# A change to a kernel

A Trainium2 kernel in raw Bass. Each change is traced through the code before it is run; then its result is given, and at the end why.

## The inputs

From the reference program:

~~~python
kernel_name = 'mk_hybrid_d2_jaxref_r8_e9aa1a'
~~~

The reference program's inputs, by name, type and shape:

~~~text
L0_attn_a_x: float32 [8, 512, 128]
L0_attn_a_Wq: float32 [128, 128]
L0_attn_a_bq: float32 [128]
L0_attn_a_Wk: float32 [128, 128]
L0_attn_a_bk: float32 [128]
L0_attn_a_Wv: float32 [128, 128]
L0_attn_a_bv: float32 [128]
L0_attn_a_Wo: float32 [128, 128]
L0_attn_a_bo: float32 [128]
L0_attn_b_W_qkv: float32 [128, 384]
L0_attn_b_u_qkv: float32 [384]
L0_attn_b_sigma_qkv: float32 [1]
L0_attn_b_W_proj: float32 [128, 128]
L0_attn_b_u_proj: float32 [128]
L0_attn_b_sigma_proj: float32 [1]
L0_ffn_Wr: float32 [128, 8]
L0_ffn_W1: float32 [8, 128, 512]
L0_ffn_W2: float32 [8, 512, 128]
L1_attn_a_norm1_w: float32 [128]
L1_attn_a_norm2_w: float32 [128]
L1_attn_a_g_wq: float32 [128, 128]
L1_attn_a_g_kv_down: float32 [128, 32]
L1_attn_a_g_k_up: float32 [32, 32]
L1_attn_a_g_v_up: float32 [32, 32]
L1_attn_a_g_wo: float32 [128, 128]
L1_attn_a_l_wq: float32 [128, 128]
L1_attn_a_l_wk: float32 [128, 32]
L1_attn_a_l_wv: float32 [128, 32]
L1_attn_a_l_wo: float32 [128, 128]
L1_attn_b_Wu: float32 [256, 128]
L1_attn_b_bu: float32 [256]
L1_attn_b_Wv: float32 [256, 128]
L1_attn_b_bv: float32 [256]
L1_attn_b_Wo: float32 [128, 256]
L1_attn_b_bo: float32 [128]
L1_attn_b_zero: float32 [8, 1]
L1_attn_b_pos: float32 [8, 255]
L1_ffn_qweights: int32 [6, 128, 128]
L1_ffn_scales: float32 [6, 128, 8]
L1_ffn_biases: float32 [6, 128]
L1_ffn_lora_a: float32 [6, 32, 128]
L1_ffn_lora_b: float32 [6, 128, 32]
L1_ffn_ln_gamma: float32 [3, 128]
L1_ffn_ln_beta: float32 [3, 128]
~~~

## The kernel

This version passes the check below. Parts that the changes do not touch are left out, as marked.

~~~python
from contextlib import ExitStack
import numpy as np
import concourse.bass as bass
from concourse import mybir
F32 = mybir.dt.float32
BF16 = mybir.dt.bfloat16
FP16 = mybir.dt.float16
I32 = mybir.dt.int32
U32 = mybir.dt.uint32
ALU = mybir.AluOpType
ACT = mybir.ActivationFunctionType
AX = mybir.AxisListType
P = 128
B, S = 8, 512
T = S // P
NT = B * T
H, HD = 16, 8
# ... lines 18 to 26 left out
        self.sem, self.per, self.lead = sem, per, lead
    def at(self, n, c=None):
        c = self.per if c is None else c
        return n * self.per + (self.lead * self.per + c)
class Waited:
    sems = {}
def hold(eng, sem, value):
    eng.wait_ge(sem, value)
    if not isinstance(value, int):
        eng.sem_inc(Waited.sems[str(eng.engine)], 1)
# ... lines 37 to 39 left out
    def at(self, n, p, c=None):
        c = self.per if c is None else c
        return n * (self.per // 2) + (self.lead * self.per + c - p * (self.per // 2))
class Stage:
# ... lines 44 to 50 left out
    def sb(self, name, shape, dt):
        return self.ctx.enter_context(self.nc.sbuf_tensor(f"{self.name}_{name}", shape, dt))
    def counter(self, name, per=1, lead=0):
        self.sems.append(self.ctx.enter_context(self.nc.semaphore(f"{self.name}_{name}")))
        s = Signal(self.sems[-1], per, lead)
        if lead:
            self.credits.append(s)
        return s
# ... lines 59 to 61 left out
        for sem in s.sems if lead else []:
# ... lines 63 to 65 left out
        for sem in self.sems:
# ... lines 67 to 71 left out
    def credit(self, eng):
        for s in self.credits:
            eng.sem_inc(s.sem, s.lead * s.per)
# ... lines 75 to 84 left out
def tiles(n):
    return bass.ds(n * T, T)
class Steps:
    def __init__(self, eng, counted, n):
        self.eng, self.counted, self.n, self.c = eng, counted, n, 0
    def did(self, ins):
        ins.then_inc(self.counted.sem, 1)
        self.c += 1
# ... lines 93 to 96 left out
class Norm:
    PER = {"layer": 2, "rms": 4, "layer_rms": 4}
    def __init__(self, st, res, eps, kind, second=None, second_steps=0, keep=None, out=None):
        self.res, self.eps, self.kind, self.second, self.also_read = res, eps, kind, second, None
        self.sums = st.sb("bn", [P, 2, T, 6], F32)
        self.mv = st.sb("mv", [P, 2, T, 2], F32)
        self.power_in = st.sb("power_in", [P, 2, T], F32)
        self.ms = st.sb("ms", [P, T], F32)
        self.minus_half = st.sb("minus_half", [P, T], F32)
        self.rstd = st.sb("rstd", [P, 2, T], F32)
        self.factor = st.sb("factor", [P, 2, T], F32)
        self.out = st.sb("normed", [P, 2, T, P], F32) if keep is None and out is None else out
# ... lines 109 to 112 left out
        self.half_set = st.counter("half_set", 1)
        self.normed = st.counter("normed", 1, 2)
        self.normed2 = st.counter("normed2", 1, 2) if kind == "layer_rms" else self.normed
    def stats(self, dve, n, p):
        steps = Steps(dve, self.stats_done, n)
        for j in range(T):
            ins = dve.bn_stats(self.sums[:, p, j, :], self.res[:, bass.ds(n * T + j, 1), :].rearrange("p a b -> p (a b)"))
        steps.did(ins)
        steps.settle()
        for j in range(T):
            ins = dve.bn_aggr(self.mv[:, p, j, :], self.sums[:, p, j, :])
        steps.did(ins)
        steps.end()
    def setup(self, pool):
        pool.memset(self.minus_half[:, :], -0.5).then_inc(self.half_set.sem, 1)
        hold(pool, self.half_set.sem, 1)
    def powers(self, pool, n, p):
# ... lines 130 to 155 left out
    def apply(self, dve, n, p, free, free_at):
# ... lines 157 to 178 left out
        self.norm, self.k, self.bank = norm, k, turned_bank
        self.xT = st.sb("xT", [P, 2, S], F32)
        self.turned = st.counter("turned", 1, 2)
# ... lines 182 to 198 left out
def linear_attention(nc, k):
    with Stage(nc, "lin") as st:
        norm = Norm(st, k.x, 1e-5, "layer")
        bank = [k.ps[:, i, :] for i in range(8)]
# ... lines 203 to 231 left out
        block = st.block()
        @block.sync
        def _(sp):
            st.credit(sp)
        @block.gpsimd
        def _(pool):
            norm.setup(pool)
            for p in range(2):
                pool.memset(vone[:, p, :, P:QUOT], 1.0).then_inc(ones_set.sem, 1)
            walk(pool, lambda n, p: norm.powers(pool, n, p), lambda n, p: None)
# ... lines 242 to 265 left out
        def _(pe):
# ... lines 267 to 275 left out
            def sums(n, p):
# ... lines 277 to 371 left out
ROW = P + 2
# ... lines 373 to 387 left out
def experts(nc, k, io, name):
    earlier, k.expert_layers = k.expert_layers, k.expert_layers + 1
    with Stage(nc, name) as st:
        row = st.sb("row", [P, 2, T, 2, ROW], F32)
        norm = Norm(st, k.x, 1e-5, "layer")
        bank = [k.ps[:, i, :] for i in range(8)]
# ... lines 394 to 440 left out
        norm.also_read = copied
# ... lines 442 to 450 left out
        turned, rT_ready = st.counter("rows_turned"), st.counter("rT_ready", 1, 2)
# ... lines 452 to 456 left out
        block = st.block()
# ... lines 458 to 568 left out
        def _(pe):
# ... lines 570 to 576 left out
            def rank(n, p):
                pe.wait_ge(routed.sem, routed.at(n, TAKEN))
                pe.matmul(ps_rank, k.before, taken[:, :, :], start=True, stop=True)
                for d in range(1, T + 1):
                    ins = pe.matmul(ps_rank[:, d:T + 1, :], k.onesb, taken[:, 0:T + 1 - d, :], start=False, stop=True,
                                    skip_group_check=True)
# ... lines 583 to 587 left out
            def turn(g, u):
# ... lines 589 to 591 left out
                pe.transpose(ps_turn[u % 2][:, 0:P], rows_in[:, u % RING, 0:P], k.ident).then_inc(turned.sem, 1)
# ... lines 593 to 611 left out
        def _(dve):
            def front(n, p):
                feed.vector(dve, n, p)
            def route(n, p):
# ... lines 616 to 626 left out
                dve.tensor_tensor(gap[:, :], best[:, :, 1], best[:, :, 0], ALU.subtract).then_inc(gap_ready.sem, 1)
# ... lines 628 to 685 left out
            def copy_rows(g, u):
                dve.wait_ge(turned.sem, turned.at(step(g, u)))
# ... lines 688 to 703 left out
def grouped_project(nc, k, name, scratch, stacks, W, rope, norm_of, h):
    HEADS = H + KVH
    with Stage(nc, name) as st:
        norm = norm_of(st)
        bank = [k.ps[:, i, :] for i in range(8)]
# ... lines 709 to 735 left out
        block = st.block()
        at = 2 * rope * 4 * T
# ... lines 738 to 759 left out
        def _(pool):
            norm.setup(pool)
            def back(n, p):
# ... lines 763 to 773 left out
                if h is not None:
                    x = k.x[:, tiles(n), :]
                    pool.tensor_tensor(x, x, h[:, tiles(n), :], ALU.add).then_inc(added.sem, 1)
# ... lines 777 to 780 left out
        def _(act):
            def turned_x(n, p):
                feed.scalar(act, n, p, qkv_ready, qkv_ready.at(n - 2))
            def copies(n, p):
                act.wait_ge(qkv_ready.sem, qkv_ready.at(n))
                act.wait_ge(vec.sem, vec.at(n - 2))
                act.activation(qk[:, p, :, :], ps_qkv[:, :, 0:HEADS * HD], ACT.Copy).then_inc(copied.sem, 1)
                act.wait_ge(sent.sems[p], sent.at(n - 2, p))
                act.activation(v[:, p, :, :], ps_qkv[:, :, HEADS * HD:QKV], ACT.Copy).then_inc(copied.sem, 1)
# ... lines 790 to 796 left out
            def high_parts(n, p):
                for which in range(2):
# ... lines 799 to 801 left out
                    act.activation(parts[:, p, 0, :], ps_turned[which][0:rows, :], ACT.Copy).then_inc(high.sem, 1)
# ... lines 803 to 838 left out
        def _(dve):
            def low_parts(n, p):
                for which in range(2):
# ... lines 842 to 844 left out
                    dve.tensor_tensor(parts[:, p, 1, :], ps_turned[which][0:rows, :], parts[:, p, 0, :], ALU.subtract).then_inc(low.sem, 1)
# ... lines 846 to 881 left out
def grouped_attention(nc, k):
    with Stage(nc, "state") as outer:
        h = outer.sb("h", [P, NT + T, P], F32)
        def latent_norm(st):
            def second(steps, pool, p):
                steps.did(pool.tensor_scalar(norm.ms[:, :], norm.ms[:, :], 1e-6, None, ALU.add))
                steps.settle()
                steps.did(pool.tensor_tensor(norm.factor[:, p, :], norm.ms[:, :], norm.minus_half[:, :], ALU.pow))
# ... lines 890 to 908 left out
        block = st.block()
        @block.gpsimd
        def _(pool):
            pool.memset(h[:, NT:NT + T, :], 0.0).then_inc(cleared.sem, 1)
            hold(pool, cleared.sem, 1)
# ... lines 914 to 924 left out
class Stacks:
# ... lines 926 to 931 left out
    def fill(self, eng, k, filled):
        free = P - self.used
        kw = self.kv_heads * S
        for p in range(2):
            zeros = k.zero_row.bitcast(self.dt)
            eng.dma_start(self.q[self.used:P, p, :, :].rearrange("p h t -> p (h t)"), zeros.to_broadcast([free, H * S])).then_inc(filled.sem, 16)
# ... lines 938 to 940 left out
            for a, b, row in rows:
                eng.dma_start(self.k[a:b, p, :, :].rearrange("p h t -> p (h t)"), row[:, 0:kw].to_broadcast([b - a, kw])).then_inc(filled.sem, 16)
            eng.dma_start(self.vpad[:, p, :, :, :].rearrange("p t h c -> p (t h c)"),
                          k.pad_row.to_broadcast([P, T * H * 32])).then_inc(filled.sem, 16)
        return 16 * 2 * (2 + len(rows))
def soft_project(nc, k, scratch, stacks):
    with Stage(nc, "sproj") as st:
        norm = Norm(st, k.x, 1e-5, "layer")
        bank = [k.ps[:, i, :] for i in range(8)]
# ... lines 950 to 963 left out
        block = st.block()
# ... lines 965 to 981 left out
        def _(pool):
            norm.setup(pool)
            def front(n, p):
                norm.powers(pool, n + 1, 1 - p)
                hold(pool, sent.sems[p], sent.at(n - 2, p))
                for which in range(2):
                    hold(pool, middle.sem, middle.at(n, which + 1))
                    pool.tensor_tensor(parts[:, p, which, 2, :], rest[:, which, :], parts[:, p, which, 1, :], ALU.subtract).then_inc(low.sem, 1)
            norm.powers(pool, 0, 0)
            walk(pool, front, lambda n, p: None)
        @block.scalar
        def _(act):
            fills = stacks.fill(act, k, filled)
            def back(n, p):
                act.wait_ge(sent.sems[p], sent.at(n - 2, p))
                for which in range(2):
                    act.wait_ge(qk_ready.sem, qk_ready.at(n, which + 1))
                    act.activation(parts[:, p, which, 0, :], ps_qk[which], ACT.Copy).then_inc(high.sem, 1)
                act.wait_ge(v_ready.sem, v_ready.at(n))
                act.activation(v[:, p, :, :], ps_v.rearrange("p (a b) -> p a b", a=T), ACT.Copy).then_inc(v_copied.sem, 1)
                for which in range(2):
                    act.wait_ge(rest_ready.sem, rest_ready.at(n, which + 1))
                    act.activation(parts[:, p, which, 1, :], rest[:, which, :], ACT.Copy).then_inc(middle.sem, 1)
            walk(act, lambda n, p: feed.scalar(act, n, p, v_ready, v_ready.at(n - 2)), back)
            act.wait_ge(filled.sem, fills)
        @block.tensor
        def _(pe):
            def front(n, p):
                feed.tensor(pe, n, p)
                pe.wait_ge(feed.xT_ready.sem, feed.xT_ready.at(n))
                for which in range(2):
                    pe.wait_ge(rest_ready.sem, rest_ready.at(n - 1, which + 1))
                    pe.matmul(ps_qk[which], k.Wqkv_s[:, which * P:(which + 1) * P], feed.xT[:, p, :],
                              start=True, stop=True).then_inc(qk_ready.sem, 1)
                pe.wait_ge(v_copied.sem, v_copied.at(n - 1))
                for j in range(T):
                    ins = pe.matmul(ps_v[:, j * P:(j + 1) * P], feed.xT[:, p, j * P:(j + 1) * P], k.Wqkv_s[:, 2 * P:3 * P],
                                    start=True, stop=True)
                ins.then_inc(v_ready.sem, 1)
            walk(pe, front, lambda n, p: None)
        @block.vector
        def _(dve):
            def back(n, p):
                dve.wait_ge(low.sem, low.at(n - 1))
                for which in range(2):
                    dve.wait_ge(high.sem, high.at(n, which + 1))
                    dve.tensor_tensor(rest[:, which, :], ps_qk[which], parts[:, p, which, 0, :], ALU.subtract).then_inc(rest_ready.sem, 1)
            norm.stats(dve, 0, 0)
            walk(dve, lambda n, p: feed.vector(dve, n, p), back)
# ... lines 1031 to 1034 left out
def attend(nc, k, name, scratch, stacks, Wo, guard, local, add_to):
# ... lines 1036 to 1040 left out
    scale = float(np.float32(HD) ** np.float32(-0.5))
# ... lines 1042 to 1048 left out
    HALF = H // 2
    LATER = 4 if guard else 5
    with Stage(nc, name) as st:
        ring = [k.ps[:, 3 * r:3 * r + 3, :].rearrange("p b f -> p (b f)") for r in range(2)]
        exp_ring = [ring[0], ring[0]] if guard else ring
        sums = [k.ps[:, 6, :], k.ps[:, 7, :]]
# ... lines 1055 to 1087 left out
        block = st.block()
        def batches(eng, body, end=None):
# ... lines 1090 to 1099 left out
        def _(sp):
            st.credit(sp)
            def load(n, p, half=None):
# ... lines 1103 to 1106 left out
                for row, first, count in q_rows:
                    sp.dma_start(qst[HD * row:HD * (row + count), p, heads, :], q[HD * first:HD * (first + count), heads, :]).then_inc(sem, 16)
                for row, part in k_rows:
                    khs = heads if kvh == H else slice(0, kvh)
                    sp.dma_start(kst[HD * row:HD * row + HD, p, khs, :], kk[HD * part:HD * part + HD, khs, :]).then_inc(sem, 16)
# ... lines 1112 to 1141 left out
        def _(pool):
            def body(n, p, first, last):
                hold(pool, loaded[0].sems[p], loaded[0].at(n, p))
                hold(pool, pv_done.sem, pv_done.at(n - 2))
                for group in range(4):
                    at = 16 * (group % 2)
                    src = v[:, p, :, 32 * group:32 * group + 32] if kvh == H else v[:, p, :, :]
                    pool.tensor_copy(vpad[:, p, :, 4 * group:4 * group + 4, at:at + HD],
                                     src.rearrange("p t (g e) -> p t g e", g=4)).then_inc(v_padded.sem, 1)
            batches(pool, body)
        @block.scalar
        def _(act):
            def copy_quotients(n):
                act.wait_ge(q_turned.sem, q_turned.at(n))
                act.wait_ge(out_ready.sem, out_ready.at(n - 1))
                act.activation(aT[:, :], sums[0], ACT.Copy).then_inc(a_ready.sem, 1)
            def drain(n, which):
                act.wait_ge(pv_done.sem, pv_done.at(n, 2 * which + 2))
                act.activation(summed[:, which, :], sums[which], ACT.Copy).then_inc(drained.sem, 1)
            def body(n, p, first, last):
                for i in range(H):
# ... lines 1163 to 1167 left out
                    act.activation(dst, src[:, 0:width], ACT.Exp, scale=scale).then_inc(exp_done.sem, 1)
# ... lines 1169 to 1175 left out
        def _(pe):
            def first_scores(n, p, h):
# ... lines 1178 to 1182 left out
                for bank, tiles_here in enumerate(CAUSAL_Q):
                    pe.wait_ge(max_done.sem, max_done.at(n, 3 * (h - 1) + bank + 1))
# ... lines 1185 to 1263 left out
        def _(dve):
            def maximum(n, h):
                for bank, tiles_here in enumerate(CAUSAL_Q):
                    dve.wait_ge(s_ready.sem, s_ready.at(n, 3 * h + bank + 1))
# ... lines 1268 to 1281 left out
            def copy_maxima(n):
                dve.wait_ge(m_turned.sem, m_turned.at(n))
                dve.wait_ge(m_stored.sem, m_stored.at(n - 1))
                dve.tensor_copy(mT[:, :], turned_max[0:3 * H, 0:S]).then_inc(m_copied.sem, 1)
# ... lines 1286 to 1301 left out
            def keep(n, i):
# ... lines 1303 to 1311 left out
                dve.tensor_tensor(these, these, mask[:, 0:w].unsqueeze(1).to_broadcast([P, blocks, w]), ALU.mult).then_inc(kept.sem, 1)
                b = 1 if local else 2
                dve.tensor_tensor(rest, rest, mask[:, 0:P].unsqueeze(1).to_broadcast([P, b, P]), ALU.mult).then_inc(kept.sem, 1)
            def body(n, p, first, last):
                for i in range(H):
# ... lines 1317 to 1321 left out
                    if i == 0 and not first:
                        divide(n - 1)
                    if i == 3 and not first:
# ... lines 1325 to 1341 left out
def soft_attention(nc, k):
    scratch = Scratch(nc, "soft", BF16, 3, H)
    def add_to(dve, n, product):
        x = k.x[:, tiles(n), :].rearrange("p a b -> p (a b)")
        yield dve.tensor_tensor(x, product, x, ALU.add)
    with Stage(nc, "stacks") as outer:
        stacks = Stacks(outer, 3, H, BF16)
# ... lines 1349 to 1493 stand in the diff
        minus_one = st.sb("minus_one", [P, T], F32)
        def rms_factor(steps, pool, p):
            ms = norm.ms[:, :]
            steps.did(pool.tensor_tensor(ms, ms, half[:, :], ALU.pow))
# ... lines 1498 to 1500 left out
            steps.did(pool.tensor_tensor(norm.factor[:, p, :], ms, minus_one[:, :], ALU.pow))
        norm = Norm(st, k.x, 1e-5, "layer_rms", rms_factor, 3)
        bank = [k.ps[:, i, :] for i in range(8)]
        feed = Feed(st, k, norm, bank[0])
        ps_uv, ps_out = bank[1:5], bank[5:7]
        vT = st.sb("vT", [P, FEAT, B, S], F32)
        uT = st.sb("uT", [P, 2, FEAT, S], F32)
        mixed = st.sb("mixed", [P, FEAT, S], F32)
        gated = st.sb("gated", [P, 2, FEAT, S], F32)
# ... lines 1510 to 1516 left out
        x_added = st.counter("x_added", 1, 2)
        norm.also_read = shortcut
        block = st.block()
# ... lines 1520 to 1526 left out
        def _(sp):
            st.credit(sp)
        @block.gpsimd
        def _(pool):
            norm.setup(pool)
            pool.memset(half[:, :], 0.5)
            pool.memset(minus_one[:, :], -1.0).then_inc(exps.sem, 1)
            hold(pool, exps.sem, 1)
            def back(n, p):
                hold(pool, norm.normed.sem, norm.normed.at(n))
                x = k.x[:, n * T:(n + 1) * T, :]
                pool.tensor_tensor(x, x, norm.out[:, p, :, :], ALU.add).then_inc(shortcut.sem, 1)
            batches(lambda n, p: norm.powers(pool, n, p), back)
        @block.scalar
        def _(act):
            def front(n, p):
                feed.scalar(act, n, p, uv_ready, uv_ready.at(n - 2))
                for c in range(2 * FEAT):
                    act.wait_ge(uv_ready.sem, uv_ready.at(n, c + 1))
                    if c == 0:
                        act.wait_ge(gated_ready.sem, gated_ready.at(n - 2))
                    to = uT[:, p, c, :] if c < FEAT else vT[:, c - FEAT, n, :]
                    act.activation(to, ps_uv[c], ACT.Silu, bias=k.buv[:, c:c + 1]).then_inc(silu_ready.sem, 1)
            batches(front, lambda n, p: None)
        @block.tensor
        def _(pe):
# ... lines 1553 to 1558 left out
            def back(n, p):
                pe.wait_ge(gated_ready.sem, gated_ready.at(n))
                pe.wait_ge(x_added.sem, x_added.at(n - 2))
# ... lines 1562 to 1569 left out
        def _(dve):
            counts = [0] * FEAT
            def did(c, ins):
                ins.then_inc(taps[c].sem, 1)
                counts[c] += 1
            def add(n, p):
# ... lines 1576 to 1578 left out
                dve.tensor_tensor(x, ps_out[p], x, ALU.add).then_inc(x_added.sem, 1)
            def back(n, p):
                dve.wait_ge(silu_ready.sem, silu_ready.at(n))
                dve.wait_ge(gated_ready.sem, gated_ready.at(n - 1))
                for lag in range(n + 1):
                    for c in range(FEAT):
                        scale = k.coef[:, c * B + lag:c * B + lag + 1]
# ... lines 1586 to 1613 left out
ROWP = {"bkv": (0, 2 * P), "bo": (2 * P, P), "b_first": (3 * P, 3 * P), "bto": (6 * P, P)}
# ... lines 1615 to 1618 left out
def setup(nc, k, ctx, io):
    def sb(name, shape, dt):
        return ctx.enter_context(nc.sbuf_tensor(name, shape, dt))
    k.x = sb("x", [P, NT + 2 * T, P], F32)
    k.ps = ctx.enter_context(nc.psum_tensor("ps", [P, 8, 512], F32))
# ... lines 1624 to 1626 left out
    k.onesb = sb("onesb", [P, P], BF16)[:, :]
    k.causal_q = sb("causal_q", [P, P], BF16)[:, :]
    k.causal_k = sb("causal_k", [P, P], BF16)[:, :]
    k.before = sb("before", [P, P], BF16)[:, :]
# ... lines 1631 to 1639 left out
    k.lin = sb("lin", [P, 6, P], F32)
# ... lines 1641 to 1667 left out
    k.gamma = w["gamma"]
    k.beta = w["beta"]
    k.b_second = w["b_second"]
# ... lines 1671 to 1678 left out
    k.ident = w["ident"]
# ... lines 1680 to 1687 left out
    k.b_first_rows = r["b_first"]
    k.bto_rows = r["bto"]
    with Stage(nc, "setup") as st:
        p32 = st.sb("p32", [32, 12 * P + P + 64], F32)
        lora_a = p32[:, 0:6 * P].rearrange("r (l i) -> r l i", l=6)
        lora_bT = p32[:, 6 * P:12 * P].rearrange("r (l i) -> r l i", l=6)
        downT, up = p32[:, 12 * P:13 * P], p32[:, 13 * P:13 * P + 64]
# ... lines 1695 to 1700 stand in the diff
        v2 = st.sb("v2", [P, 2], F32)
        vn = st.sb("vn", [P, 2], F32)
        rv = st.sb("rv", [P, 2], F32)
        wv = st.sb("wv", [P, 4], F32)
# ... lines 1705 to 1709 left out
        sigma = st.sb("sigma", [P, 2], F32)
        rsig = st.sb("rsig", [P, 2], F32)
        minus_half = st.sb("minus_half", [P, 2], F32)
        wkv = k.ps[:, 7, 0:64]
# ... lines 1714 to 1719 stand in the diff
        consts = st.counter("consts", 1)
        pool_done = st.counter("pool_powers", 1)
        vec = st.counter("vec", 1)
        ten = st.counter("products", 1)
        block = st.block()
        @block.sync
        def _(sp):
            sp.dma_start(row[:, :], io["rows"]).then_inc(row_loaded.sem, 16)
            sp.dma_start(pack[:, :], io["pack"]).then_inc(loaded.sem, 16)
            sp.dma_start(p32[:, :], io["p32"]).then_inc(loaded.sem, 16)
            sp.dma_start(q[:, :, :], io["qweights"].rearrange("l o i -> o l i")).then_inc(loaded.sem, 16)
            for tile, name in ((k.identb, "identb"), (k.onesb, "onesb"), (k.causal_q, "causal_q"),
                               (k.causal_k, "causal_k"), (k.before, "before")):
                sp.dma_start(tile, io[name].bitcast(BF16)).then_inc(loaded.sem, 16)
            xv = io["x"].rearrange("n (j p) f -> p (n j) f", p=P)
            for h in range(4):
                sp.dma_start(k.x[:, 8 * h:8 * h + 8, :], xv[:, 8 * h:8 * h + 8, :]).then_inc(x_loaded.sem, 16)
            hold(sp, loaded.sem, 16 * 8)
            hold(sp, x_loaded.sem, 16 * 4)
        @block.gpsimd
        def _(pool):
            pool.memset(k.x[:, NT:NT + 2 * T, :], 0.0).then_inc(consts.sem, 1)
            pool.memset(minus_half[:, :], -0.5).then_inc(consts.sem, 1)
            pool.memset(rows[:, :], 0.0).then_inc(rows_clear.sem, 1)
            hold(pool, split.sem, 1)
            pool.tensor_tensor(rest[:, 0, :], row[:, :], rows[0:1, :], ALU.subtract).then_inc(rests.sem, 1)
            hold(pool, split.sem, 2)
            pool.tensor_tensor(rest[:, 1, :], rest[:, 0, :], part[:, :], ALU.subtract).then_inc(rests.sem, 1)
            hold(pool, consts.sem, 2)
            hold(pool, vec.sem, 4)
            pool.tensor_tensor(rv[:, :], vn[:, :], minus_half[:, :], ALU.pow).then_inc(pool_done.sem, 1)
            hold(pool, vec.sem, 7)
# ... lines 1752 to 1758 stand in the diff
            act.activation(part[:, :], rest[:, 0, :], ACT.Copy).then_inc(split.sem, 1)
            act.activation(rows[32:33, :], rest[:, 0, :], ACT.Copy).then_inc(split.sem, 1)
            act.wait_ge(rests.sem, 2)
            act.activation(rows[64:65, :], rest[:, 1, :], ACT.Copy).then_inc(split.sem, 1)
        @block.tensor
        def _(pe):
            pe.wait_ge(loaded.sem, 16 * 8)
            def turned_and_low_rank(l):
                if l == 0:
                    pe.wait_ge(vec.sem, 2)
                o = k.ps[:, 5 + l // 4, (l % 4) * P:(l % 4 + 1) * P]
                pe.matmul(o, w[:, l, :], k.ident, start=True, stop=False)
                return pe.matmul(o, lora_a[:, l, :], lora_bT[:, l, :], start=False, stop=True)
            for c in range(3):
                pe.matmul(k.ps[:, 0, 0:1], k.WqkvT[:, c * P:(c + 1) * P], k.u_qkv[:, c:c + 1], start=(c == 0), stop=(c == 2))
            pe.matmul(k.ps[:, 0, 1:2], k.WprojT, k.u_proj, start=True, stop=True).then_inc(ten.sem, 1)
            turned_and_low_rank(0)
            pe.wait_ge(vec.sem, 3)
            pe.matmul(k.ps[:, 1, 0:2], k.ones, v2[:, :], start=True, stop=True).then_inc(ten.sem, 1)
            turned_and_low_rank(1)
            pe.wait_ge(vec.sem, 5)
            for c in range(3):
                pe.matmul(k.ps[:, 2, c:c + 1], k.Wqkv[:, c * P:(c + 1) * P], v[:, 0:1], start=True, stop=True)
            pe.matmul(k.ps[:, 2, 3:4], k.Wproj, v[:, 1:2], start=True, stop=True).then_inc(ten.sem, 1)
            turned_and_low_rank(2)
            pe.wait_ge(vec.sem, 6)
            for c in range(3):
                pe.matmul(k.ps[:, 3, 0:1], k.ones, wv2[:, c:c + 1], start=(c == 0), stop=(c == 2))
            pe.matmul(k.ps[:, 3, 1:2], k.ones, wv2[:, 3:4], start=True, stop=True).then_inc(ten.sem, 1)
# ... lines 1788 to 1790 left out
            for c in range(3):
                pe.matmul(k.ps[:, 4, 0:1], k.ones, sg[:, c:c + 1], start=(c == 0), stop=(c == 2))
            pe.matmul(k.ps[:, 4, 1:2], k.ones, sg[:, 3:4], start=True, stop=True).then_inc(ten.sem, 1)
            pe.matmul(wkv, downT, up, start=True, stop=True).then_inc(ten.sem, 1)
# ... lines 1795 to 1800 stand in the diff
                ins.then_inc(vec.sem, 1)
                count[0] += 1
                dve.wait_ge(vec.sem, count[0])
            did(dve.tensor_scalar(w[:, :, :], q[:, :, :], 1.0 / 7.5, -1.0, ALU.mult, ALU.add))
            grouped = w[:, :, :].rearrange("o l (g i) -> o (l g) i", g=8)
            scales = k.scales.unsqueeze(2).to_broadcast([P, 6 * 8, 16])
            did(dve.tensor_tensor(grouped, grouped, scales, ALU.mult))
            dve.wait_ge(ten.sem, 1)
            dve.tensor_copy(v[:, :], k.ps[:, 0, 0:2]).then_inc(consts.sem, 1)
# ... lines 1810 to 1812 left out
            did(dve.tensor_copy(vn[:, :], k.ps[:, 1, 0:2]))
# ... lines 1814 to 1816 left out
            dve.tensor_copy(wv[:, :], k.ps[:, 2, 0:4]).then_inc(consts.sem, 1)
# ... lines 1818 to 1820 left out
            did(dve.tensor_copy(ss[:, :], k.ps[:, 3, 0:2]))
# ... lines 1822 to 1827 left out
            did(dve.reciprocal(rsig[:, :], k.ps[:, 4, 0:2]))
# ... lines 1829 to 1832 left out
            dve.tensor_scalar(k.Wproj_s[:, :], k.Wproj, sigma[:, 1:2], None, ALU.mult)
            dve.wait_ge(ten.sem, 6)
            dve.tensor_scalar(k.Wg[:, 0:P], k.g_wq, k.norm1, None, ALU.mult)
# ... lines 1836 to 1843 stand in the diff
        block = st.block()
        @block.sync
        def _(sp):
            ov = out.rearrange("n (j p) f -> p (n j) f", p=P)
            for h in range(4):
                sp.dma_start(ov[:, 8 * h:8 * h + 8, :], k.x[:, 8 * h:8 * h + 8, :]).then_inc(stored.sem, 16)
            hold(sp, stored.sem, 4 * 16)
STAGES = ["lin", "moe1", "soft", "moe2", "grouped", "ffn1", "toep", "ffn2"]
def hybrid_kernel(nc, io, out, stages=None):
    todo = STAGES if stages is None else stages
    k = Kept()
    with ExitStack() as ctx:
        for eng in (nc.sync, nc.gpsimd, nc.vector, nc.tensor):
            Waited.sems[str(eng.engine)] = ctx.enter_context(nc.semaphore(f"waits_{len(Waited.sems)}"))
        setup(nc, k, ctx, io)
        if "lin" in todo:
# ... lines 1860 to 1887 left out
    block = (idx[:, None] // HD == idx[None, :] // HD).astype(np.float32)
# ... lines 1889 to 1926 left out
    for n, (_, width) in PACK.items():
# ... lines 1928 to 1948 left out
def kernel(**inputs):
# ... lines 1950 to 1955 left out
    for name, a in laid_out(inputs).items():
        a = _np.ascontiguousarray(a)
        arrays[f"in_{name}"] = a
        io[name] = nc.dram_tensor(f"in_{name}", a.shape, _mybir.dt.from_np(a.dtype), kind="ExternalInput").ap()
# ... lines 1960 to 1963 left out
~~~

## The check

Each version is built for the chip and then run in the instruction-level simulator with its race detector on. The run must end, and the outputs must be finite and agree with the reference within bounds. A version can fail by a data race, a semaphore race, a deadlock, NaN or inf, wrong values, a read of memory that it has not written, or a refusal by the build. The simulator fills memory that was never written with NaN and refuses most reads of bytes that still belong to an earlier tile. The race detector takes semaphore waits and drains, with what follows from them, as order. Queue order serves between TensorE's matmuls and transposes, except in the row-tile case below; on another engine it does not order a compute instruction's write after an earlier compute instruction's read, whatever the distance. It also counts as data races, when nothing orders them, two engines on one PSUM bank and 32-partition quadrant, reads included; two matmuls from different row tiles of one tiling mode into one bank and quadrant; and two Pool instructions in which different Q7 cores both read or both write the same 16 partitions, the cores being counted from each operand's start partition. A wait on an engine's compute instruction covers its earlier compute instructions. Most reads of SBUF or PSUM bytes last written under another tensor's name are refused, padding included.

## Change 1, to the kernel above

~~~diff
--- before.py
+++ after.py
@@ -1349,145 +1349,198 @@
         soft_project(nc, k, scratch, stacks)
         attend(nc, k, "soft", scratch, stacks, k.Wproj_s[:, :], True, False, add_to)
 def feed_forward(nc, k, name):
-    HALF = B // 2
-    UNITS = 3 * HALF
+    BLOCKS = 3
+    UNITS = BLOCKS * B
+    Y = 3
+    def need(eng, signal, value):
+        if value > 0:
+            eng.wait_ge(signal.sem, value)
     with Stage(nc, name) as st:
-        norm = Norm(st, k.x, 1e-5, "layer")
         bank = [k.ps[:, i, :] for i in range(8)]
-        ps_x, ps_z, ps_h = bank[0:2], bank[4:6], bank[6:8]
-        ps_y = bank[2:4] + bank[0:2]
-        h = st.sb("h", [P, HALF, S], F32)
+        ps_x, ps_y, ps_z, ps_h = bank[0], bank[1:4], bank[4:6], bank[6:8]
+        h = st.sb("h", [P, B, S], F32)
+        entry = st.sb("entry", [P, 2, T, P], F32)
         z = st.sb("z", [P, 2, T, P], F32)
         yT = st.sb("yT", [P, 2, S], F32)
+        bn = st.sb("bn", [P, T, 6], F32)
+        xmv = st.sb("xmv", [P, 2, T, 2], F32)
+        xpin = st.sb("xpin", [P, T], F32)
+        xrstd = st.sb("xrstd", [P, 2, T], F32)
         sums = st.sb("sums", [P, T, 6], F32)
         mv = st.sb("umv", [P, 2, T, 2], F32)
         pin = st.sb("pin", [P, T], F32)
         rstd = st.sb("urstd", [P, 2, T], F32)
-        turned = st.counter("turned", 1, 2)
-        h_set = st.counter("h_set", 1, 1)
-        first_ready = st.counter("first_ready", UNITS)
-        stats = st.counter("unit_stats", 2 * UNITS, 1)
-        power = st.counter("unit_power", 2 * UNITS, 1)
-        z_ready = st.counter("z_ready", UNITS, 1)
-        z_turned = st.counter("z_turned", UNITS, 1)
-        gelu_ready = st.counter("gelu_ready", UNITS, 1)
-        second_ready = st.counter("second_ready", UNITS, 1)
-        h_added = st.counter("h_added", UNITS, 1)
-        back_turned = st.counter("back_turned", 1, 1)
-        x_added = st.counter("x_added", 1, 2)
+        minus_half = st.sb("minus_half", [P, T], F32)
+        half_set = st.counter("half_set")
+        x_stats = st.counter("x_stats", 2)
+        x_power = st.counter("x_power", 2)
+        normed = st.counter("normed")
+        turned = st.counter("turned")
+        h_set = st.counter("h_set")
+        first_ready = st.counter("first_ready")
+        stats = st.counter("unit_stats", 2)
+        power = st.counter("unit_power", 2)
+        z_ready = st.counter("z_ready")
+        z_turned = st.counter("z_turned")
+        gelu_ready = st.counter("gelu_ready")
+        second_ready = st.counter("second_ready")
+        h_added = st.counter("h_added")
+        back_turned = st.counter("back_turned")
+        x_added = st.counter("x_added")
         block = st.block()
-        @block.sync
-        def _(sp):
-            st.credit(sp)
         @block.gpsimd
         def _(pool):
-            norm.setup(pool)
-            with pool.Fori(0, 2) as i:
-                for b in range(HALF):
-                    norm.powers(pool, i * HALF + b, b % 2)
-                for u in range(UNITS):
-                    hold(pool, stats.sem, stats.at(i, 2 * u + 2))
-                    hold(pool, z_ready.sem, z_ready.at(i, u - 1))
-                    hold(pool, power.sem, power.at(i, 2 * u))
-                    pool.tensor_scalar(pin[:, :], mv[:, u % 2, :, 1], 1e-5, None, ALU.add).then_inc(power.sem, 1)
-                    hold(pool, power.sem, power.at(i, 2 * u + 1))
-                    pool.tensor_tensor(rstd[:, u % 2, :], pin[:, :], norm.minus_half[:, :], ALU.pow).then_inc(power.sem, 1)
+            pool.memset(minus_half[:, :], -0.5).then_inc(half_set.sem, 1)
+            pool.wait_ge(half_set.sem, 1)
+            def entry_power(b):
+                pool.wait_ge(x_stats.sem, x_stats.at(b))
+                need(pool, x_power, x_power.at(b - 1))
+                pool.tensor_scalar(xpin[:, :], xmv[:, b % 2, :, 1], 1e-5, None, ALU.add).then_inc(x_power.sem, 1)
+                pool.wait_ge(x_power.sem, x_power.at(b, 1))
+                need(pool, normed, normed.at(b - 2))
+                pool.tensor_tensor(xrstd[:, b % 2, :], xpin[:, :], minus_half[:, :], ALU.pow).then_inc(x_power.sem, 1)
+            def unit_power(u):
+                pool.wait_ge(stats.sem, stats.at(u))
+                need(pool, power, power.at(u - 1))
+                pool.tensor_scalar(pin[:, :], mv[:, u % 2, :, 1], 1e-5, None, ALU.add).then_inc(power.sem, 1)
+                pool.wait_ge(power.sem, power.at(u, 1))
+                need(pool, z_ready, z_ready.at(u - 2))
+                pool.tensor_tensor(rstd[:, u % 2, :], pin[:, :], minus_half[:, :], ALU.pow).then_inc(power.sem, 1)
+            entry_power(0)
+            entry_power(1)
+            for u in range(UNITS):
+                if u + 2 < B:
+                    entry_power(u + 2)
+                unit_power(u)
         @block.scalar
         def _(act):
-            with act.Fori(0, 2) as i:
-                for b in range(HALF):
-                    n = i * HALF + b
-                    act.wait_ge(turned.sem, turned.at(n))
-                    act.wait_ge(back_turned.sem, back_turned.at(i * HALF, 0))
-                    act.activation(h[:, b, :], ps_x[b % 2], ACT.Copy).then_inc(h_set.sem, 1)
-                for u in range(UNITS):
-                    act.wait_ge(z_turned.sem, z_turned.at(i, u + 1))
-                    act.wait_ge(second_ready.sem, second_ready.at(i, u - 1))
-                    act.activation(yT[:, u % 2, :], ps_z[u % 2], ACT.Gelu, bias=k.beta[:, u // HALF:u // HALF + 1],
-                                   scale=k.gamma[:, u // HALF:u // HALF + 1]).then_inc(gelu_ready.sem, 1)
+            def copy_in(b):
+                act.wait_ge(turned.sem, turned.at(b))
+                act.activation(h[:, b, :], ps_x, ACT.Copy).then_inc(h_set.sem, 1)
+            def scale(u):
+                act.wait_ge(power.sem, power.at(u))
+                need(act, z_turned, z_turned.at(u - 2))
+                for j in range(T):
+                    ins = act.activation(z[:, u % 2, j, :], ps_y[u % Y][:, j * P:(j + 1) * P], ACT.Copy, scale=rstd[:, u % 2, j:j + 1])
+                ins.then_inc(z_ready.sem, 1)
+            def gelu(u):
+                act.wait_ge(z_turned.sem, z_turned.at(u))
+                need(act, second_ready, second_ready.at(u - 2))
+                act.activation(yT[:, u % 2, :], ps_z[u % 2], ACT.Gelu, bias=k.beta[:, u // B:u // B + 1],
+                               scale=k.gamma[:, u // B:u // B + 1]).then_inc(gelu_ready.sem, 1)
+            copy_in(0)
+            copy_in(1)
+            for t in range(UNITS + 1):
+                if t < UNITS:
+                    scale(t)
+                if t + 2 < B:
+                    copy_in(t + 2)
+                if t >= 1:
+                    gelu(t - 1)
         @block.tensor
         def _(pe):
-            with pe.Fori(0, 2) as i:
-                for b in range(HALF):
-                    n = i * HALF + b
-                    pe.wait_ge(norm.normed.sem, norm.normed.at(n))
-                    pe.wait_ge(h_set.sem, h_set.at(i * HALF + b - 2) if b >= 2 else h_set.at(i * HALF, 0))
-                    pe.wait_ge(x_added.sem, x_added.at(i * HALF, 0))
-                    for j in range(T):
-                        ins = pe.transpose(ps_x[b % 2][:, j * P:(j + 1) * P], norm.out[:, b % 2, j, :], k.ident)
-                    ins.then_inc(turned.sem, 1)
-                for t in range(-1, UNITS + 2):
-                    if t + 1 < UNITS:
-                        u, b = t + 1, (t + 1) % HALF
-                        if u < HALF:
-                            pe.wait_ge(h_set.sem, h_set.at(i * HALF + b))
-                        else:
-                            pe.wait_ge(h_added.sem, h_added.at(i, u - HALF + 1))
-                        pe.wait_ge(z_ready.sem, z_ready.at(i, u - 3))
-                        for j in range(T):
-                            o = ps_y[u % 4][:, j * P:(j + 1) * P]
-                            pe.matmul(o, h[:, b, j * P:(j + 1) * P], k.lin[:, 2 * (u // HALF), :], start=True, stop=False)
-                            ins = pe.matmul(o, k.onesb, k.b_first_rows[:, (u // HALF) * P:(u // HALF + 1) * P], start=False, stop=True)
-                        ins.then_inc(first_ready.sem, 1)
-                    if t >= 2:
-                        u = t - 2
-                        pe.wait_ge(gelu_ready.sem, gelu_ready.at(i, u + 1))
-                        pe.wait_ge(h_added.sem, h_added.at(i, u - 1))
-                        pe.matmul(ps_h[u % 2], k.lin[:, 2 * (u // HALF) + 1, :], yT[:, u % 2, :],
-                                  start=True, stop=True).then_inc(second_ready.sem, 1)
-                    if 1 <= t <= UNITS:
-                        u = t - 1
-                        pe.wait_ge(z_ready.sem, z_ready.at(i, u + 1))
-                        pe.wait_ge(gelu_ready.sem, gelu_ready.at(i, u - 1))
-                        for j in range(T):
-                            ins = pe.transpose(ps_z[u % 2][:, j * P:(j + 1) * P], z[:, u % 2, j, :], k.ident)
-                        ins.then_inc(z_turned.sem, 1)
-                for b in range(HALF):
-                    pe.wait_ge(h_added.sem, h_added.at(i, UNITS - HALF + b + 1))
-                    if b >= 2:
-                        pe.wait_ge(x_added.sem, x_added.at(i * HALF + b - 2))
-                    for j in range(T):
-                        ins = pe.transpose(ps_x[b % 2][:, j * P:(j + 1) * P], h[:, b, j * P:(j + 1) * P], k.ident)
-                    ins.then_inc(back_turned.sem, 1)
+            def turn_in(b):
+                pe.wait_ge(normed.sem, normed.at(b))
+                need(pe, h_set, h_set.at(b - 1))
+                for j in range(T):
+                    ins = pe.transpose(ps_x[:, j * P:(j + 1) * P], entry[:, b % 2, j, :], k.ident)
+                ins.then_inc(turned.sem, 1)
+            def first(u):
+                l, b = u // B, u % B
+                if l == 0:
+                    pe.wait_ge(h_set.sem, h_set.at(b))
+                else:
+                    pe.wait_ge(h_added.sem, h_added.at(u - B))
+                need(pe, z_ready, z_ready.at(u - Y))
+                y = ps_y[u % Y]
+                pe.matmul(y, k.onesb, k.b_first_rows[:, l * P:(l + 1) * P].unsqueeze(1).to_broadcast([P, T, P]), start=True, stop=True)
+                for j in range(T):
+                    ins = pe.matmul(y[:, j * P:(j + 1) * P], h[:, b, j * P:(j + 1) * P], k.lin[:, 2 * l, :], start=False, stop=True,
+                                    skip_group_check=True)
+                ins.then_inc(first_ready.sem, 1)
+            def turn_z(u):
+                pe.wait_ge(z_ready.sem, z_ready.at(u))
+                need(pe, gelu_ready, gelu_ready.at(u - 2))
+                for j in range(T):
+                    ins = pe.transpose(ps_z[u % 2][:, j * P:(j + 1) * P], z[:, u % 2, j, :], k.ident)
+                ins.then_inc(z_turned.sem, 1)
+            def second(u):
+                pe.wait_ge(gelu_ready.sem, gelu_ready.at(u))
+                need(pe, h_added, h_added.at(u - 2))
+                pe.matmul(ps_h[u % 2], k.lin[:, 2 * (u // B) + 1, :], yT[:, u % 2, :], start=True, stop=True).then_inc(second_ready.sem, 1)
+            def turn_out(b):
+                pe.wait_ge(h_added.sem, h_added.at(UNITS - B + b))
+                need(pe, x_added, x_added.at(b - 1))
+                for j in range(T):
+                    ins = pe.transpose(ps_x[:, j * P:(j + 1) * P], h[:, b, j * P:(j + 1) * P], k.ident)
+                ins.then_inc(back_turned.sem, 1)
+            turn_in(0)
+            turn_in(1)
+            for t in range(-1, UNITS + 3):
+                if t + 1 < UNITS:
+                    first(t + 1)
+                if 0 <= t - 2 < UNITS:
+                    second(t - 2)
+                if 0 <= t - 1 < UNITS:
+                    turn_z(t - 1)
+                if 2 <= t + 3 < B:
+                    turn_in(t + 3)
+                if t - 3 >= UNITS - B and t - 3 < UNITS:
+                    turn_out(t - 3 - (UNITS - B))
         @block.vector
         def _(dve):
-            norm.stats(dve, 0, 0)
-            norm.stats(dve, 1, 1)
-            with dve.Fori(0, 2) as i:
-                for b in range(HALF):
-                    n = i * HALF + b
-                    norm.apply(dve, n, b % 2, turned, turned.at(n - 2))
-                    norm.stats(dve, n + 2, b % 2)
-                for t in range(UNITS + 2):
-                    if t < UNITS:
-                        u = t
-                        dve.wait_ge(first_ready.sem, first_ready.at(i, u + 1))
-                        hold(dve, stats.sem, stats.at(i, 2 * u))
-                        for j in range(T):
-                            ins = dve.bn_stats(sums[:, j, :], ps_y[u % 4][:, j * P:(j + 1) * P])
-                        ins.then_inc(stats.sem, 1)
-                        hold(dve, stats.sem, stats.at(i, 2 * u + 1))
-                        for j in range(T):
-                            ins = dve.bn_aggr(mv[:, u % 2, j, :], sums[:, j, :])
-                        ins.then_inc(stats.sem, 1)
-                    if 1 <= t <= UNITS:
-                        u = t - 1
-                        dve.wait_ge(power.sem, power.at(i, 2 * u + 2))
-                        dve.wait_ge(z_turned.sem, z_turned.at(i, u - 1))
-                        for j in range(T):
-                            ins = dve.tensor_scalar(z[:, u % 2, j, :], ps_y[u % 4][:, j * P:(j + 1) * P], mv[:, u % 2, j, 0:1],
-                                                    rstd[:, u % 2, j:j + 1], ALU.subtract, ALU.mult)
-                        ins.then_inc(z_ready.sem, 1)
-                    if t >= 2:
-                        u, b = t - 2, (t - 2) % HALF
-                        dve.wait_ge(second_ready.sem, second_ready.at(i, u + 1))
-                        dve.scalar_tensor_tensor(h[:, b, :], ps_h[u % 2], k.b_second[:, u // HALF:u // HALF + 1], h[:, b, :],
-                                                 ALU.add, ALU.add).then_inc(h_added.sem, 1)
-                for b in range(HALF):
-                    n = i * HALF + b
-                    dve.wait_ge(back_turned.sem, back_turned.at(n))
-                    x = k.x[:, tiles(n), :].rearrange("p a b -> p (a b)")
-                    dve.tensor_tensor(x, ps_x[b % 2], x, ALU.add).then_inc(x_added.sem, 1)
+            def entry_stats(b):
+                need(dve, x_stats, x_stats.at(b - 1))
+                for j in range(T):
+                    ins = dve.bn_stats(bn[:, j, :], k.x[:, b * T + j, :])
+                ins.then_inc(x_stats.sem, 1)
+                dve.wait_ge(x_stats.sem, x_stats.at(b, 1))
+                need(dve, normed, normed.at(b - 2))
+                need(dve, x_power, x_power.at(b - 2))
+                for j in range(T):
+                    ins = dve.bn_aggr(xmv[:, b % 2, j, :], bn[:, j, :])
+                ins.then_inc(x_stats.sem, 1)
+            def apply(b):
+                dve.wait_ge(x_power.sem, x_power.at(b))
+                need(dve, turned, turned.at(b - 2))
+                for j in range(T):
+                    ins = dve.tensor_scalar(entry[:, b % 2, j, :], k.x[:, b * T + j, :], xmv[:, b % 2, j, 0:1], xrstd[:, b % 2, j:j + 1],
+                                            ALU.subtract, ALU.mult)
+                ins.then_inc(normed.sem, 1)
+            def unit_stats(u):
+                dve.wait_ge(first_ready.sem, first_ready.at(u))
+                need(dve, stats, stats.at(u - 1))
+                for j in range(T):
+                    ins = dve.bn_stats(sums[:, j, :], ps_y[u % Y][:, j * P:(j + 1) * P])
+                ins.then_inc(stats.sem, 1)
+                dve.wait_ge(stats.sem, stats.at(u, 1))
+                need(dve, power, power.at(u - 2))
+                for j in range(T):
+                    ins = dve.bn_aggr(mv[:, u % 2, j, :], sums[:, j, :])
+                ins.then_inc(stats.sem, 1)
+            def add_h(u):
+                dve.wait_ge(second_ready.sem, second_ready.at(u))
+                b, l = u % B, u // B
+                dve.scalar_tensor_tensor(h[:, b, :], ps_h[u % 2], k.b_second[:, l:l + 1], h[:, b, :], ALU.add, ALU.add).then_inc(h_added.sem, 1)
+            def add_x(b):
+                dve.wait_ge(back_turned.sem, back_turned.at(b))
+                x = k.x[:, b * T:(b + 1) * T, :].rearrange("p a b -> p (a b)")
+                dve.tensor_tensor(x, ps_x, x, ALU.add).then_inc(x_added.sem, 1)
+            for b in range(3):
+                entry_stats(b)
+                if b:
+                    apply(b - 1)
+            for t in range(UNITS + 4):
+                if t < UNITS:
+                    unit_stats(t)
+                if t + 2 < B:
+                    apply(t + 2)
+                if t + 3 < B:
+                    entry_stats(t + 3)
+                if 0 <= t - 2 < UNITS:
+                    add_h(t - 2)
+                if t - 4 >= UNITS - B and t - 4 < UNITS:
+                    add_x(t - 4 - (UNITS - B))
 def token_mixer(nc, k, name="mix"):
     with Stage(nc, name) as st:
         half = st.sb("half", [P, T], F32)
@@ -1695,6 +1748,8 @@
         q = st.sb("q", [P, 6, P], I32)
         w = st.sb("w", [P, 6, P], F32)
         row = st.sb("row", [1, ROW_W], F32)
+        row_mean = st.sb("row_mean", [1, 3], F32)
+        lin_mean = st.sb("lin_mean", [P, 3], F32)
         part = st.sb("row_part", [1, ROW_W], BF16)
         rest = st.sb("row_rest", [1, 2, ROW_W], F32)
         v = st.sb("v", [P, 2], F32)
@@ -1714,6 +1769,8 @@
         loaded = st.counter("loaded", 1)
         x_loaded = st.counter("x_loaded", 1)
         row_loaded = st.counter("row_loaded", 1)
+        row_centred = st.counter("row_centred", 1)
+        lin_centred = st.counter("lin_centred", 1)
         rows_clear = st.counter("rows_clear", 1)
         split = st.counter("row_parts", 1)
         rests = st.counter("row_rests", 1)
@@ -1752,7 +1809,7 @@
             pool.tensor_tensor(rw[:, :], ss[:, :], minus_half[:, :], ALU.pow).then_inc(pool_done.sem, 1)
         @block.scalar
         def _(act):
-            act.wait_ge(row_loaded.sem, 16)
+            act.wait_ge(row_centred.sem, 3)
             act.wait_ge(rows_clear.sem, 1)
             act.activation(rows[0:1, :], row[:, :], ACT.Copy).then_inc(split.sem, 1)
             act.wait_ge(rests.sem, 1)
@@ -1795,6 +1852,13 @@
             turned_and_low_rank(5).then_inc(ten.sem, 1)
         @block.vector
         def _(dve):
+            dve.wait_ge(row_loaded.sem, 16)
+            biases = row[:, ROWP["b_first"][0]:ROWP["b_first"][0] + 3 * P].rearrange("p (l o) -> p l o", l=3)
+            dve.tensor_reduce(row_mean[:, :], biases, AX.X, ALU.add).then_inc(row_centred.sem, 1)
+            dve.wait_ge(row_centred.sem, 1)
+            dve.tensor_scalar(row_mean[:, :], row_mean[:, :], 1.0 / P, None, ALU.mult).then_inc(row_centred.sem, 1)
+            dve.wait_ge(row_centred.sem, 2)
+            dve.tensor_tensor(biases, biases, row_mean[:, :].unsqueeze(2).to_broadcast([1, 3, P]), ALU.subtract).then_inc(row_centred.sem, 1)
             dve.wait_ge(loaded.sem, 16 * 8)
             count = [0]
             def did(ins):
@@ -1836,8 +1900,13 @@
             dve.tensor_scalar(k.Wg[:, P:QKV], wkv, k.norm1, None, ALU.mult)
             dve.tensor_scalar(k.Wl[:, :], k.l_wqkv, k.norm2, None, ALU.mult)
             dve.wait_ge(ten.sem, 7)
-            dve.tensor_copy(k.lin[:, 0:4, :].rearrange("p a b -> p (a b)"), k.ps[:, 5, :])
-            did(dve.tensor_copy(k.lin[:, 4:6, :].rearrange("p a b -> p (a b)"), k.ps[:, 6, 0:2 * P]))
+            lins = k.ps[:, 5:7, :].rearrange("p b (l o) -> p (b l) o", l=4)[:, 0:6, :]
+            dve.tensor_reduce(lin_mean[:, :], lins[:, 0:6:2, :], AX.X, ALU.add).then_inc(lin_centred.sem, 1)
+            dve.tensor_copy(k.lin[:, 1:6:2, :], lins[:, 1:6:2, :])
+            dve.wait_ge(lin_centred.sem, 1)
+            dve.tensor_scalar(lin_mean[:, :], lin_mean[:, :], 1.0 / P, None, ALU.mult).then_inc(lin_centred.sem, 1)
+            dve.wait_ge(lin_centred.sem, 2)
+            did(dve.tensor_tensor(k.lin[:, 0:6:2, :], lins[:, 0:6:2, :], lin_mean[:, :].unsqueeze(2).to_broadcast([P, 3, P]), ALU.subtract))
 def finish(nc, k, out):
     with Stage(nc, "store") as st:
         stored = st.counter("stored")
~~~

### Trace

1. The hunks, in order:
- `feed_forward`, set-up: `Norm` goes. Own tiles come in (`entry`, `bn`, `xmv`, `xpin`, `xrstd`, `minus_half`). `h` grows to 8 tiles. Banks become `ps_x` 0, `ps_y` 1-3, `ps_z` 4-5, `ps_h` 6-7. Counters lose their credits, and the sync block goes.
- Pool, scalar, tensor, vector streams: `Fori` is unrolled to 24 units. Scaling moves to ACT without subtracting the mean. The bias becomes one 512-wide matmul.
- `setup`: `row_mean`, `lin_mean`, `row_centred`, `lin_centred` are added. ACT waits for `row_centred` 3. DVE centres the bias row and the even `k.lin` matrices.

2. Counters. With `per=1, lead=0`, `at(b)` is b+1. With `per=2`, `at(b)` is 2b+2 and `at(b, 1)` is 2b+1. `need` drops values of zero or less, so `at(-1)` and `at(-2)` are skipped. No counter has a lead, so `self.credits` receives nothing from these counters and the missing `st.credit(sp)` leaves no wait short. The clearing code of `Stage` is left out.

3. Is the dropped mean subtraction right? z was (y - mean)·rstd. Now `lins[:, 0:6:2, :]` is reduced along the output axis, scaled by 1/128 and subtracted from each row of W. The PSUM block is `w[:, l, :]` transposed, inputs on partitions and outputs free, so the centred axis is the one LayerNorm averages. The bias columns 3P..6P are centred in the same way. y then has mean near zero and the same variance, and `bn_aggr` still gives the variance at index 1. Units use `k.lin[:, 2 * l, :]`, the even ones; odd matrices are copied unchanged. Values agree.

4. Bias centring in `setup`. DVE waits `row_loaded` 16, reduces into `row_mean` (1), waits 1, scales in place (2), waits 2, subtracts in place (3). ACT reads `row` only at 3. Pool reads `row` after `split` 1, which ACT sets after 3. The same-engine read-after-write hazard on VectorE, which the Trainium skill describes on its VectorE page, is met by these waits. `row_mean` is written before its first read. Closed.

5. `lin` centring. After `ten` 7 all six blocks stand in banks 5 and 6: l=0..3 fill bank 5, l=4,5 fill columns 0-255 of bank 6. The view has eight blocks and takes 0:6, so the unwritten half of bank 6 is not read. The block stride of 128 continues over the 512-element bank, so `(b l)` merges. The subtraction has one PSUM input and one SBUF input, within the limit of one PSUM tensor input. PE is finished with the banks by `ten` 7. The copy of the odd blocks carries no increment, but the final `did` is later on DVE and its wait covers it. `vec` still gains one count there. Closed.

6. First-layer matmul. `pe.matmul(y, k.onesb, ...to_broadcast([P, T, P]), start=True, stop=True)` writes 512 fp32 columns, one full bank, from a bf16 source with 4·128 elements. The output is written as 2-D and the source as 3-D; element counts agree, and a bank is contiguous. Whether the builder insists on equal dimension counts is not shown. The four following matmuls have `start=False`, so they add on columns whose bits the first set; the first clears the whole bank only before them. `skip_group_check=True` matches the form in `rank`. No later `start=True` falls in that bank until the next unit with the same u%3. Values: bias plus h·W, as before.

7. PSUM exchange. `first(u)` waits `z_ready.at(u - Y)`: u=3 waits 1, u=23 waits 21. DVE reads the same bank in `unit_stats`, and ACT reads after `power.at(u)`, itself after `stats.at(u)`. So DVE and ACT never meet on the bank, and PE follows both. `ps_z` is rewritten after `gelu_ready(u-2)`, `ps_h` after `h_added(u-2)`. `ps_x`: `turn_in(b)` waits `h_set(b-1)`. The first `turn_out(0)` has no x_added wait, but PE has passed `first(7)`, which waits `h_set` 8. Closed.

8. SBUF reuse. `xmv[b%2]` is rewritten after `normed(b-2)` and `x_power(b-2)`, so after both readers. `bn` follows `x_stats(b-1)`. `xpin` and `pin` follow the previous pow. `xrstd` waits `normed(b-2)`; `rstd` waits `z_ready(u-2)`; `mv` waits `power(u-2)`. `entry` waits `turned(b-2)`. `z` waits `z_turned(u-2)`, `yT` waits `second_ready(u-2)`. `add_h(u)` overwrites `h` after `second_ready(u)`, which on PE is later than `first(u)`. `add_x(b)` overwrites `k.x` behind `back_turned`, downstream of `normed` and so of both DVE reads. Closed.

9. Deadlock, opening. DVE does stats 0, stats 1, apply 0, stats 2, apply 1. Stats 2 needs `normed` 1 and `x_power` 2, both available. Pool gives entry powers 0 and 1. PE `turn_in(1)` needs `h_set` 1, given by the initial `copy_in(0)`. At t=-1 PE issues `first(0)`, then `turn_in(2)`. That needs `apply(2)`, in DVE t=0 behind `unit_stats(0)`, whose `first(0)` was already issued. Pool runs `entry_power(2)` before `unit_power(0)`, and stats 2 is done. No cycle.

10. Middle trip, t=4. PE `first(5)` needs `h_set` 6, from `copy_in(5)` in ACT t=3, behind `scale(3)`; that needs `power(3)` and `z_turned(1)`, both from earlier PE trips. `second(2)` needs `gelu(2)` from ACT t=3, with `turn_z(2)` in PE t=3. `turn_z(3)` needs `scale(3)`. `turn_in(7)` needs `apply(7)` in DVE t=5, behind `add_h(2)` at DVE t=4, whose `second(2)` is earlier in this PE trip, and behind `unit_stats(5)`, whose `first(5)` is too. It also needs `h_set` 7, `copy_in(6)` in ACT t=4 behind `scale(4)`; `turn_in(6)` was PE t=3. No cycle.

11. Block change and end. At PE t=7, `first(8)` needs `h_added` 1, from DVE t=2. `turn_out(0)` comes at t=19, needing `add_h(16)` at DVE t=18, and `turn_out(7)` at t=26, the last trip of `range(-1, 27)`. It needs `add_x(6)` in DVE t=26, whose `turn_out(6)` was PE t=25. `add_x(7)` is DVE t=27, the last trip of `range(28)`. ACT's last `gelu(23)` is at t=24, PE's `second(23)` at t=25. All counts reach 24 or 8.

12. Operand legality. `act.activation(..., ACT.Copy, scale=rstd[:, u % 2, j:j + 1])` takes a `[128, 1]` pointer scale from SBUF; the Trainium skill states on its ScalarE page that scale may be a per-partition pointer. It names special Copy operand handling without detail, a small remaining doubt. Pool touches only SBUF tiles. `bn_stats` reads PSUM on DVE as before. Tile growth is about 8 KiB per partition for `h`, well below the larger stages such as `vT`, so no sum is needed.

13. Weighing. No data race, no unmet wait and no changed value was found. The riskiest access is the reuse of a `ps_y` bank among PE, DVE and ACT, now with three banks; it closes with `need(pe, z_ready, z_ready.at(u - Y))` behind `act.wait_ge(power.sem, power.at(u))`. What remains is possible builder objections to the broadcast matmul shape or the pointer scale under Copy. The forecast is a pass.

Verdict before the run: it passes the check (chance of passing: 83 in 100).

### Result

The version passed the check. It also gave the right result on a Trainium2 chip.

## Why change 1 passed

A near version deadlocked:

~~~text
DeadlockException: Deadlock detected!
simulate(): machine quiescent with 7 timeline(s) still parked — deadlock:
  Core 0: PE waits for DVE, DVE waits for PE.
  The program has branches, so an instruction said to be still to come may never run.
  Core 0: PE is stuck at I-16679 (EventSemaphore, just before kernel.py:1446): ffn1_normed (Sem216) is 5 and must be >= 6. DVE I-17239 (TensorScalarPtr, kernel.py:1507) would add 1, but comes 15 instructions after I-17221, where DVE is stuck; 2 more instructions would add to it.
[cut]
~~~

From that version to this one:

~~~diff
--- before.py
+++ after.py
@@ -1480,10 +1480,10 @@
                 if t + 1 < UNITS:
                     first(t + 1)
-                if 2 <= t + 3 < B:
-                    turn_in(t + 3)
                 if 0 <= t - 2 < UNITS:
                     second(t - 2)
                 if 0 <= t - 1 < UNITS:
                     turn_z(t - 1)
+                if 2 <= t + 3 < B:
+                    turn_in(t + 3)
                 if t - 3 >= UNITS - B and t - 3 < UNITS:
                     turn_out(t - 3 - (UNITS - B))
~~~

The place most easily broken is the order inside the tensor loop. At t=2 `turn_in(5)` runs `pe.wait_ge(normed.sem, normed.at(b))`, which needs 6. `apply(5)` supplies the sixth count in vector trip t=3, behind `add_h(0)` of trip t=2. `add_h(0)` waits `second_ready` 1, which `second(0)` gives in the tensor engine's own trip t=2.

The passing version issues `second(t - 2)` first, so `add_h(0)` can finish. `unit_stats(3)`, also ahead of `apply(5)`, has its `first(3)` already issued. `gelu(0)`, which `second(0)` needs, waits for `turn_z(0)` of trip t=1 and stands on ACT behind `scale(1)` and `copy_in(3)`, whose `first(1)` and `turn_in(3)` PE issues at t=0.

The near version put `turn_in(t + 3)` before `second(t - 2)`. Its message fits exactly: `ffn1_normed` is 5 and must be 6, and the missing increment comes from a TensorScalarPtr on DVE behind I-17221. The lines shown do not name what I-17221 waits for, but they say that DVE waits for PE, and the code leaves only the `second_ready` wait of `add_h(0)`: `first(3)` and `turn_in(3)`, the other PE work that DVE awaits between `apply(4)` and `apply(5)`, stand ahead of `turn_in(5)` in PE's stream. PE then waits for DVE and DVE for PE.

The rule comes from the code and the message: an engine parked at a wait issues nothing later in its stream, so a wait must not precede the instruction that its own release depends on. The chip result was right, as stated.

The trace in hindsight. Step 10 decided it: at t=4 it noted that `add_h(2)` stands ahead of `apply(7)` and that "`second(2)` is earlier in this PE trip". That is the order the near version breaks, there first at t=2 with `turn_in(5)`. Step 13 ranked the `ps_y` reuse as riskiest instead.

Step 11 is false in "All counts reach 24 or 8": `unit_stats` and `unit_power` have per 2 and reach 48, `x_stats` and `x_power` reach 16, and `half_set` reaches 1.

The result settles the doubts of steps 6 and 12: the broadcast bias matmul and the pointer scale under Copy are accepted. Step 2 left the clearing code of `Stage` unseen.

To carry over. When a software-pipelined loop is reordered on one engine, follow each wait through the other engine's program order, and check that no instruction needed to release it comes later in the waiting engine's own trip.
